# A change to a kernel

A Trainium2 kernel in raw Bass. Each change is traced through the code before it is run; then its result is given, and at the end why.

## The inputs

From the reference program:

~~~python
kernel_name = 'mk_rec_standalone_d1_rec_r8_e1a572'
~~~

The reference program's inputs, by name, type and shape:

~~~text
r_last_memory: float32 [2048, 64]
r_all_memory: float32 [2048, 50, 64]
r_seq_item: int32 [2048, 50]
L0_rec_Wr: float32 [64, 64]
L0_rec_Ur: float32 [64, 64]
L0_rec_Vr_w: float32 [64]
L0_rec_Vr_b: float32 []
~~~

## The kernel

This version passes the check below.

~~~python
from contextlib import ExitStack
import concourse.bass as bass
from concourse import mybir
F32 = mybir.dt.float32
BF16 = mybir.dt.bfloat16
I32 = mybir.dt.int32
ALU = mybir.AluOpType
ACT = mybir.ActivationFunctionType
AX = mybir.AxisListType
BATCH, SEQ, HID, ITEMS = 2048, 50, 64, 5000
P = 128
PAIR = 2 * SEQ
SUPERS = BATCH // (2 * P)
CHUNKS = PAIR // 2
GROUPS = -(-CHUNKS // 4)
RUN = 128
MAJORS = -(-ITEMS // RUN)
WHOLE = ITEMS // RUN
TAIL = ITEMS - WHOLE * RUN
ROWS = 2 * MAJORS
PARTS = 3
BATCH_PAIRS = 8
SLOTS = P // BATCH_PAIRS
UNIT = 4
NU = BATCH_PAIRS // UNIT
OUT_BANKS = 3
PLAIN = 16
LEAD = 11
AB = 4
STAGES = 4
HEAD = 7
HEAD_SLOT = SLOTS - HEAD
FIRST_LEAD = 6
CODES_SLOT = 1
SCORES_SLOT = GROUPS + 2 - HEAD
KINDS = 5
X_PIECES = ((0, 1), (1, 4), (4, 8), (8, GROUPS))
STORES = 3
def chunks_of(g):
    return range(4 * g, min(4 * g + 4, CHUNKS))
def pool_makes_a(j, i):
    return isinstance(j, int) and j in (0, SUPERS - 2, SUPERS - 1) and i % AB == AB - 1 and i < SLOTS - 1
def made_by_pool(j, i):
    if isinstance(j, int):
        return sum(pool_makes_a(*divmod(n, SLOTS)) for n in range(SLOTS * j + i))
    return made_by_pool(1, 0)
def count_a(j, i):
    return SLOTS * j + i - made_by_pool(j, i)
def softmax_slot(k, scatter):
    return SCORES_SLOT + k - (0 if scatter else 1)
def kind_of(g):
    return g % 2 if g < 6 else 2 if g == 6 else 3 + (g - 7) % 2
def group_at(j, slot, lag):
    at = slot - lag
    if -HEAD <= at < GROUPS - HEAD:
        s, g = j + 1, at + HEAD
    elif at >= HEAD_SLOT:
        s, g = j + 2, at - HEAD_SLOT
    else:
        return None
    if isinstance(j, int) and not 0 <= s < SUPERS:
        return None
    return s, g
def unit_before(i):
    if i >= OUT_BANKS:
        return i - OUT_BANKS
    units = NU * SLOTS
    return max(k for k in range(units) if k % OUT_BANKS == i) - units
def number(s, g):
    return GROUPS * s + g
def freed(s, g):
    return number(s, g) - (1 if g else 0)
def wait(eng, sem, value):
    if not isinstance(value, int) or value > 0:
        eng.wait_ge(sem, value)
def steps(eng, last, body, first=0):
    for j in range(first):
        body(j)
    with eng.Fori(first, last) as j:
        body(j)
    for j in range(last, SUPERS):
        body(j)
def build(nc, last_memory, all_memory, seq_item, Wr, Ur, Vr_w, Vr_b, out):
    x_dram = all_memory.rearrange("(t p r) s h -> t p (r s h)", p=P, r=2)
    last_dram = last_memory.rearrange("(t p r) h -> p t (r h)", p=P, r=2)
    item_dram = seq_item.rearrange("(t p r) s -> p t (r s)", p=P, r=2)
    out_rows = out.rearrange("(t i g r) n -> t i r g n", i=SLOTS, g=BATCH_PAIRS, r=2)
    with ExitStack() as ctx:
        def sb(name, shape, dt=F32):
            return ctx.enter_context(nc.sbuf_tensor(name, shape, dt))
        def bank(name):
            return ctx.enter_context(nc.psum_tensor(name, [P, 512], F32))
        def sem(name):
            return ctx.enter_context(nc.semaphore(name))
        ident = sb("ident", [P, P])
        w_nat = sb("w_nat", [HID, 3, HID])
        w_t = sb("w_t", [P, 2, HID])
        v_col = sb("v_col", [P, 1])
        v_w = sb("v_w", [P, 4, 32])
        vb_col = sb("vb_col", [P, 1])
        iota_a = sb("iota_a", [P, ROWS], BF16)
        iota_b = sb("iota_b", [P, RUN], BF16)
        last_in = sb("last_in", [P, SUPERS, P])
        last_nat = sb("last_nat", [P, SUPERS, 2, 2, HID])
        last_t = sb("last_t", [P, SUPERS, 2, P])
        item = sb("item", [P, SUPERS, PAIR], I32)
        it_f = sb("it_f", [P, SUPERS, PAIR])
        it_neg = sb("it_neg", [P, SUPERS, PAIR])
        it_code = sb("it_code", [P, SUPERS, PAIR])
        it_minor = sb("it_minor", [P, SUPERS, PAIR])
        codes2 = sb("codes2", [PAIR, SUPERS, 2, P, 2], BF16)
        x = sb("x", [P, PAIR * HID])
        xt = sb("xt", [P, KINDS, 2, 512])
        h = sb("h", [P, 2, 512])
        s_sb = sb("s_sb", [P, 512])
        sc = sb("sc", [P, PAIR])
        sc_max = sb("sc_max", [P, 2])
        sc_sub = sb("sc_sub", [P, PAIR])
        e = sb("e", [P, PAIR])
        e_sum = sb("e_sum", [P, 2])
        e_inv = sb("e_inv", [P, 2])
        prob = sb("prob", [P, PAIR])
        prob_t = sb("prob_t", [PAIR, P])
        rest1 = sb("rest1", [PAIR, P])
        rest2 = sb("rest2", [PAIR, P])
        ones = sb("ones", [PAIR, P])
        parts = sb("parts", [PAIR, PARTS, P], BF16)
        parts2 = sb("parts2", [PAIR, P, PARTS, 2], BF16)
        a_w = [sb(f"a_w{i}", [PAIR, BATCH_PAIRS, PARTS, ROWS], BF16) for i in range(AB)]
        oh = [sb(f"oh{i}", [PAIR, 2 * BATCH_PAIRS, ROWS], BF16) for i in range(PLAIN // 2)]
        b_w = [sb(f"b_w{i}", [PAIR, 2 * BATCH_PAIRS, RUN], BF16) for i in range(PLAIN // 2)]
        stage = [sb(f"stage{i}", [ROWS, BATCH_PAIRS, RUN]) for i in range(STAGES)]
        xt_ps = bank("xt_ps")
        a_ps = [bank(f"a_ps{i}") for i in range(2)]
        s_ps = bank("s_ps")
        misc_ps = bank("misc_ps")
        out_ps = [bank(f"out_ps{i}") for i in range(OUT_BANKS)]
        SETUP_BANKS = [*out_ps, misc_ps]
        zeroed = sem("zeroed")
        consts = sem("consts")
        w_loaded = sem("w_loaded")
        w_twice = sem("w_twice")
        v_loaded = sem("v_loaded")
        vb_loaded = sem("vb_loaded")
        last_loaded = sem("last_loaded")
        rest_loaded = sem("rest_loaded")
        item_loaded = sem("item_loaded")
        last_twice = sem("last_twice")
        v_ready = sem("v_ready")
        setup_ps = sem("setup_ps")
        setup_sb = sem("setup_sb")
        last_rest = sem("last_rest")
        item_step = sem("item_step")
        codes_ps = sem("codes_ps")
        codes_sb = sem("codes_sb")
        x_loaded = [sem(f"x_loaded{i}") for i in range(len(X_PIECES))]
        xt_full = sem("xt_full")
        xt_low = sem("xt_low")
        xt_high = sem("xt_high")
        first_filled = sem("first_filled")
        fill_0 = sem("fill_0")
        fill_1 = sem("fill_1")
        a_full = sem("a_full")
        h_ready = sem("h_ready")
        h_used = sem("h_used")
        s_ready = sem("s_ready")
        st_full = sem("st_full")
        softmax_step = sem("softmax_step")
        e_ready = sem("e_ready")
        pt_full = sem("pt_full")
        pt_ready = sem("pt_ready")
        part_step = sem("part_step")
        spread = sem("spread")
        oh_ready = sem("oh_ready")
        ab_ready = sem("ab_ready")
        a_by_pool = sem("a_by_pool")
        out_full = sem("out_full")
        out_ready = sem("out_ready")
        stored = [sem(f"stored{i}") for i in range(STAGES)]
        block = ctx.enter_context(nc.Block())
        def make_a(eng, j, i, done):
            n = SLOTS * j + i
            pairs = slice(BATCH_PAIRS * i, BATCH_PAIRS * (i + 1))
            half = slice(BATCH_PAIRS * (i % 2), BATCH_PAIRS * (i % 2 + 1))
            eng.wait_ge(oh_ready, n + 1)
            eng.wait_ge(out_full, NU * (n + 1 + PLAIN - AB))
            shape = (PAIR, BATCH_PAIRS, PARTS, ROWS // 2, 2)
            plain = oh[i % PLAIN // 2][:, half, :].rearrange("k g (m a) -> k g m a", a=2).unsqueeze(2)\
                .to_broadcast(shape)
            weight = parts2[:, pairs, :, :].unsqueeze(3).to_broadcast(shape)
            eng.tensor_tensor(a_w[i % AB][:, :, :, :].rearrange("k g c (m a) -> k g c m a", a=2), plain, weight,
                              ALU.mult).then_inc(done, 1)
        def first_fill(tile, half, copied):
            part = slice(HID * (1 - half), HID * (2 - half))
            return (xt[part, tile, half, :].rearrange("p (c q) -> p c q", q=P),
                    copied[part, 0:P].unsqueeze(1).to_broadcast((HID, 4, P)))
        @block.sync
        def _(sp):
            def load_x(s, piece):
                g0, g1 = X_PIECES[piece]
                lo, hi = 4 * g0 * P, min(4 * g1, CHUNKS) * P
                sp.dma_start(x[:, lo:hi], x_dram[s, :, lo:hi]).then_inc(x_loaded[piece], 16)
            def reload_x(s, piece):
                if isinstance(s, int) and s >= SUPERS:
                    return
                sp.wait_ge(xt_full, number(s - 1, X_PIECES[piece][1]))
                load_x(s, piece)
            def fill_last(s, row):
                for half in range(2):
                    part = slice(HID * (1 - half), HID * (2 - half))
                    def copy(tile, c0, c1, r, done):
                        dst = xt[part, tile, half, c0 * P:c1 * P].rearrange("p (c q) -> p c q", q=P)
                        src = last_t[part, s, r, :].unsqueeze(1).to_broadcast((HID, c1 - c0, P))
                        sp.dma_start(dst, src).then_inc(done, 16)
                    if row == 0:
                        if not isinstance(s, int) or s > 0:
                            copy(0, 0, 4, 0, fill_0)
                            copy(1, 0, 4, 0, fill_0)
                        copy(2, 0, 1, 0, fill_0)
                        copy(2, 1, 4, 1, fill_0)
                    else:
                        copy(3, 0, 4, 1, fill_1)
                        copy(4, 0, 4, 1, fill_1)
            def refill_last(s, row):
                if isinstance(s, int) and s >= SUPERS:
                    return
                sp.wait_ge(a_full, number(s - 1, GROUPS if row else 7))
                if isinstance(s, int) and s == 1:
                    sp.wait_ge(last_rest, len(SETUP_BANKS))
                fill_last(s, row)
            def body(j, scatter=True, slots=range(SLOTS)):
                for slot in slots:
                    for at, s in ((slot, j + 2), (slot - SLOTS, j + 3)):
                        for piece, (_, end) in enumerate(X_PIECES):
                            if at == end - HEAD:
                                reload_x(s, piece)
                        if at == 8 - HEAD:
                            refill_last(s, 0)
                        if at == GROUPS + 1 - HEAD:
                            refill_last(s, 1)
                    if scatter:
                        buf = slot % STAGES
                        sp.wait_ge(out_ready, OUT_BANKS + NU * (SLOTS * j + slot + 1))
                        for r in range(2):
                            rows = out_rows[j, slot, r, :, 0:WHOLE * RUN].rearrange("g (m c) -> m g c", c=RUN)
                            sp.dma_start(rows, stage[buf][MAJORS * r:MAJORS * r + WHOLE, :, :])\
                              .then_inc(stored[buf], 16)
                        sp.dma_start(out_rows[j, slot, :, :, WHOLE * RUN:ITEMS],
                                     stage[buf][WHOLE:ROWS:MAJORS, :, 0:TAIL]).then_inc(stored[buf], 16)
            for k, w in enumerate((Ur, Wr)):
                sp.dma_start(w_nat[:, k, :], w).then_inc(w_loaded, 16)
            sp.dma_start(last_in[:, 0, :], last_dram[:, 0, :]).then_inc(last_loaded, 16)
            load_x(0, 0)
            load_x(0, 1)
            for r in range(2):
                sp.dma_start(v_col[HID * r:HID * (r + 1), :], Vr_w.rearrange("(h a) -> h a", a=1))\
                  .then_inc(v_loaded, 16)
            sp.dma_start(item[:, :, :], item_dram).then_inc(item_loaded, 16)
            sp.dma_start(last_in[:, 1:SUPERS, :], last_dram[:, 1:SUPERS, :]).then_inc(rest_loaded, 16)
            load_x(0, 2)
            sp.wait_ge(setup_sb, 2)
            fill_last(0, 0)
            fill_last(0, 1)
            sp.dma_start(vb_col[:, :], Vr_b.rearrange("(b a) -> b a", a=1).to_broadcast((P, 1)))\
              .then_inc(vb_loaded, 16)
            load_x(0, 3)
            body(-2, scatter=False, slots=range(HEAD_SLOT, SLOTS))
            body(-1, scatter=False)
            steps(sp, SUPERS - 3, body)
            for buf in range(STAGES):
                sp.wait_ge(stored[buf], 16 * STORES * SUPERS * (SLOTS // STAGES))
        @block.gpsimd
        def _(pool):
            pool.memset(v_w[:, :, :], 0.0).then_inc(zeroed, 1)
            pool.memset(ident[:, :], 0.0).then_inc(consts, 1)
            pool.wait_ge(consts, 1)
            pool.affine_select(out=ident[:, :], in_=ident[:, :], compare_op=ALU.not_equal, fill=1.0, base=0,
                               pattern=[[-1, P]], channel_multiplier=1).then_inc(consts, 1)
            pool.memset(ones[:, :], 1.0)
            pool.iota(iota_a[:, :], pattern=[[1, ROWS]], base=0, channel_multiplier=0,
                      allow_small_or_imprecise_dtypes=True)
            pool.iota(iota_b[:, :], pattern=[[1, RUN]], base=0, channel_multiplier=0,
                      allow_small_or_imprecise_dtypes=True).then_inc(consts, 1)
            def body(j):
                s = j + 1
                if isinstance(s, int) and s >= SUPERS:
                    return
                pool.wait_ge(pt_ready, s + 1)
                wait(pool, spread, s)
                pool.tensor_tensor(parts[:, 0, :], prob_t[:, :], ones[:, :], ALU.mult).then_inc(part_step, 1)
                pool.wait_ge(part_step, 5 * s + 1)
                pool.tensor_tensor(rest1[:, :], prob_t[:, :], parts[:, 0, :], ALU.subtract).then_inc(part_step, 1)
                pool.wait_ge(part_step, 5 * s + 2)
                pool.tensor_tensor(parts[:, 1, :], rest1[:, :], ones[:, :], ALU.mult).then_inc(part_step, 1)
                pool.wait_ge(part_step, 5 * s + 3)
                pool.tensor_tensor(rest2[:, :], rest1[:, :], parts[:, 1, :], ALU.subtract).then_inc(part_step, 1)
                pool.wait_ge(part_step, 5 * s + 4)
                pool.tensor_tensor(parts[:, 2, :], rest2[:, :], ones[:, :], ALU.mult).then_inc(part_step, 1)
            def body_and_a(j):
                pool.wait_ge(spread, j + 1)
                for i in range(SLOTS):
                    if i == SLOTS - AB:
                        body(j)
                    if pool_makes_a(j, i):
                        make_a(pool, j, i, a_by_pool)
            pool.wait_ge(consts, 3)
            body(-1)
            body_and_a(0)
            with pool.Fori(1, SUPERS - 2) as j:
                body(j)
            for j in range(SUPERS - 2, SUPERS):
                body_and_a(j)
        @block.scalar
        def _(act):
            act.wait_ge(setup_ps, 1)
            act.activation(w_t[:, :, :], misc_ps[:, 0:P], ACT.Copy).then_inc(setup_sb, 1)
            act.wait_ge(setup_ps, 2)
            act.activation(last_t[:, 0, :, :], a_ps[0][:, 0:2 * P], ACT.Copy).then_inc(setup_sb, 1)
            for half in range(2):
                dst, src = first_fill(0, half, a_ps[0])
                act.activation(dst, src, ACT.Copy).then_inc(first_filled, 1)
            def copy_last(k):
                first = 1 + 2 * k
                n = min(2, SUPERS - first)
                act.wait_ge(setup_ps, 3 + k)
                act.activation(last_t[:, first:first + n, :, :], SETUP_BANKS[k][:, 0:2 * n * P], ACT.Copy)\
                   .then_inc(last_rest, 1)
            def body(j, scatter=True, slots=range(SLOTS)):
                s = j + 1
                chain = not isinstance(s, int) or 0 <= s < SUPERS
                for slot in slots:
                    if not scatter and 0 <= (k := slot - CODES_SLOT) < SUPERS // 2:
                        act.wait_ge(codes_ps, k + 1)
                        act.activation(codes2[:, 2 * k:2 * k + 2, :, :, :].rearrange("k t c q a -> k (t c q) a"),
                                       out_ps[k % OUT_BANKS][0:PAIR, :].unsqueeze(2).to_broadcast((PAIR, 4 * P, 2)),
                                       ACT.Copy).then_inc(codes_sb, 1)
                    if (at := group_at(j, slot, 2)) is not None:
                        g, n = at[1], len(chunks_of(at[1])) * P
                        act.wait_ge(a_full, number(*at) + 1)
                        wait(act, h_used, freed(*at))
                        act.activation(h[:, g % 2, 0:n], a_ps[g % 2][:, 0:n], ACT.Tanh).then_inc(h_ready, 1)
                    if (at := group_at(j, slot, 0)) is not None:
                        g, n = at[1], len(chunks_of(at[1])) * P
                        act.wait_ge(xt_full, number(*at) + 1)
                        wait(act, a_full, freed(*at))
                        act.activation(xt[0:HID, kind_of(g), 0, 0:n], xt_ps[0:HID, 0:n], ACT.Copy)\
                           .then_inc(xt_low, 1)
                        if scatter:
                            act.activation(xt[HID:P, kind_of(g), 1, 0:n], xt_ps[HID:P, 0:n], ACT.Copy)\
                               .then_inc(xt_high, 1)
                    if not scatter and j == -2 and 0 <= slot - HEAD_SLOT - 3 < len(SETUP_BANKS):
                        copy_last(slot - HEAD_SLOT - 3)
                    if chain and slot == SCORES_SLOT:
                        act.wait_ge(h_used, number(s, GROUPS))
                        if not scatter:
                            act.wait_ge(vb_loaded, 16)
                        wait(act, st_full, s)
                        act.activation(s_sb[:, :], s_ps[:, :], ACT.Identity, bias=vb_col[:, 0:1]).then_inc(s_ready, 1)
                    if chain and slot == softmax_slot(2, scatter):
                        act.wait_ge(softmax_step, 6 * s + 3)
                        act.activation(e[:, :], sc_sub[:, :], ACT.Exp).then_inc(e_ready, 1)
                    if chain and slot == softmax_slot(3, scatter):
                        act.wait_ge(pt_full, s + 1)
                        wait(act, part_step, 5 * s)
                        act.activation(prob_t[:, :], misc_ps[0:PAIR, 0:P], ACT.Copy).then_inc(pt_ready, 1)
                    if scatter:
                        buf = slot % STAGES
                        wait(act, stored[buf], 16 * STORES * ((SLOTS // STAGES) * j + slot // STAGES))
                        for u in range(NU):
                            act.wait_ge(out_full, NU * PLAIN + NU * (SLOTS * j + slot) + u + 1)
                            act.activation(stage[buf][:, UNIT * u:UNIT * (u + 1), :],
                                           out_ps[(NU * slot + u) % OUT_BANKS][0:ROWS, 0:UNIT * RUN],
                                           ACT.Copy).then_inc(out_ready, 1)
            body(-2, scatter=False, slots=range(HEAD_SLOT, SLOTS))
            body(-1, scatter=False)
            act.wait_ge(codes_sb, SUPERS // 2)
            act.sem_inc(out_ready, OUT_BANKS)
            steps(act, SUPERS - 2, body, first=1)
        @block.vector
        def _(dve):
            def item_math(k):
                f, t = it_f[:, :, :], it_neg[:, :, :]
                if k == 0:
                    dve.wait_ge(item_loaded, 16)
                    dve.tensor_copy(f, item[:, :, :]).then_inc(item_step, 1)
                    return
                dve.wait_ge(item_step, k)
                if k == 1:
                    ins = dve.tensor_scalar(t, f, 0.0, float(ITEMS), ALU.is_lt, ALU.mult)
                elif k == 2:
                    ins = dve.tensor_tensor(f, f, t, ALU.add)
                elif k == 3:
                    ins = dve.tensor_scalar(f, f, -1.0, float(MAJORS * RUN), ALU.max, ALU.min)
                elif k == 4:
                    ins = dve.tensor_scalar(t, f, 1.0 / RUN, -(RUN - 1) / (2.0 * RUN), ALU.mult, ALU.add)
                elif k == 5:
                    ins = dve.tensor_scalar(t, t, ROUND, None, ALU.add)
                elif k == 6:
                    ins = dve.tensor_scalar(t, t, -ROUND, 0.0, ALU.add, ALU.max)
                elif k == 7:
                    ins = dve.tensor_scalar(t, t, float(MAJORS - 1), None, ALU.min)
                elif k == 8:
                    flat = "p t q -> p (t q)"
                    ins = dve.scalar_tensor_tensor(it_minor[:, :, :].rearrange(flat), t.rearrange(flat), -float(RUN),
                                                   f.rearrange(flat), ALU.mult, ALU.add)
                else:
                    assert k == ITEM_STEPS - 1
                    dve.tensor_copy(it_code[:, :, 0:SEQ], t[:, :, 0:SEQ])
                    ins = dve.tensor_scalar(it_code[:, :, SEQ:PAIR], t[:, :, SEQ:PAIR], float(MAJORS), None, ALU.add)
                ins.then_inc(item_step, 1)
            def softmax_head(s):
                dve.wait_ge(st_full, s + 1)
                wait(dve, softmax_step, 6 * s)
                for t in range(4):
                    for_j = 4 if t < 3 else 1
                    for_c = 4 if t < 3 else 2
                    src = misc_ps[:, :].rearrange("p (c j m) -> p j c m", c=4, j=4)
                    dst = sc[:, 32 * t:32 * t + 8 * for_j if t < 3 else PAIR]
                    ins = dve.tensor_copy(dst.rearrange("p (j c m) -> p j c m", j=for_j, c=for_c),
                                          src[:, 0:for_j, 0:for_c, 2 * t:2 * t + 2])
                ins.then_inc(softmax_step, 1)
                by_row = lambda ap: ap[:, :].rearrange("p (r s) -> p r s", r=2)
                dve.wait_ge(softmax_step, 6 * s + 1)
                dve.tensor_reduce(sc_max[:, :], by_row(sc), AX.X, ALU.max).then_inc(softmax_step, 1)
                dve.wait_ge(softmax_step, 6 * s + 2)
                dve.tensor_tensor(by_row(sc_sub), by_row(sc), sc_max[:, :].unsqueeze(2).to_broadcast((P, 2, SEQ)),
                                  ALU.subtract).then_inc(softmax_step, 1)
            def softmax_tail(s):
                by_row = lambda ap: ap[:, :].rearrange("p (r s) -> p r s", r=2)
                dve.wait_ge(e_ready, s + 1)
                dve.tensor_reduce(e_sum[:, :], by_row(e), AX.X, ALU.add).then_inc(softmax_step, 1)
                dve.wait_ge(softmax_step, 6 * s + 4)
                dve.reciprocal(e_inv[:, :], e_sum[:, :]).then_inc(softmax_step, 1)
                dve.wait_ge(softmax_step, 6 * s + 5)
                wait(dve, pt_full, s)
                dve.tensor_tensor(by_row(prob), by_row(e), e_inv[:, :].unsqueeze(2).to_broadcast((P, 2, SEQ)),
                                  ALU.mult).then_inc(softmax_step, 1)
            def spread_parts(s):
                dve.wait_ge(part_step, 5 * (s + 1))
                wait(dve, ab_ready, count_a(s, 0))
                if isinstance(s, int) and s > 0 and made_by_pool(s, 0) > made_by_pool(s - 1, 0):
                    dve.wait_ge(a_by_pool, made_by_pool(s, 0))
                dve.tensor_copy(parts2[:, :, :, :],
                                parts[:, :, :].rearrange("k c q -> k q c").unsqueeze(3)
                                .to_broadcast((PAIR, P, PARTS, 2))).then_inc(spread, 1)
                dve.wait_ge(spread, s + 1)
            def make_plain(s, i):
                n = SLOTS * s + i
                pairs = slice(BATCH_PAIRS * i, BATCH_PAIRS * (i + 2))
                kg = (PAIR, 2 * BATCH_PAIRS)
                dve.wait_ge(out_full, NU * (n + 2))
                two = "k (m a) -> k m a"
                ib = iota_b[0:PAIR, :].rearrange(two, a=2).unsqueeze(1).to_broadcast((*kg, RUN // 2, 2))
                minor = codes2[:, s, 1, pairs, :].unsqueeze(2).to_broadcast((*kg, RUN // 2, 2))
                dve.tensor_tensor(b_w[i % PLAIN // 2][:, :, :].rearrange("k g (m a) -> k g m a", a=2), ib, minor,
                                  ALU.is_equal)
                ia = iota_a[0:PAIR, :].rearrange(two, a=2).unsqueeze(1).to_broadcast((*kg, ROWS // 2, 2))
                code = codes2[:, s, 0, pairs, :].unsqueeze(2).to_broadcast((*kg, ROWS // 2, 2))
                dve.tensor_tensor(oh[i % PLAIN // 2][:, :, :].rearrange("k g (m a) -> k g m a", a=2), ia, code,
                                  ALU.is_equal).then_inc(oh_ready, 2)
            def last_twice_over(first, last):
                for r in range(2):
                    ins = dve.tensor_copy(last_nat[:, first:last, r, :, :],
                                          last_in[:, first:last, HID * r:HID * (r + 1)].unsqueeze(2)
                                          .to_broadcast((P, last - first, 2, HID)))
                ins.then_inc(last_twice, 1)
            def place_v():
                dve.wait_ge(zeroed, 1)
                dve.wait_ge(v_loaded, 2 * 16)
                for t in range(4):
                    for half in range(2):
                        rows = slice(HID * half, HID * (half + 1))
                        ins = dve.tensor_copy(v_w[rows, t, 2 * t + half:2 * t + half + 1], v_col[rows, 0:1])
                ins.then_inc(v_ready, 1)
            def body(j, scatter=True, slots=range(SLOTS)):
                s = j + 1
                chain = not isinstance(s, int) or 0 <= s < SUPERS
                for slot in slots:
                    if not scatter and (at := group_at(j, slot, 0)) is not None:
                        g, n = at[1], len(chunks_of(at[1])) * P
                        dve.wait_ge(xt_full, number(*at) + 1)
                        wait(dve, a_full, freed(*at))
                        dve.tensor_copy(xt[HID:P, kind_of(g), 1, 0:n], xt_ps[HID:P, 0:n]).then_inc(xt_high, 1)
                    if not scatter and j == -2:
                        if slot == HEAD_SLOT + 1:
                            place_v()
                        if slot == HEAD_SLOT + 2:
                            dve.wait_ge(rest_loaded, 16)
                            last_twice_over(1, SUPERS)
                        for k in range(2 * (slot - HEAD_SLOT - 2), 2 * (slot - HEAD_SLOT - 1)):
                            if 0 <= k < ITEM_STEPS:
                                item_math(k)
                    if scatter:
                        if not pool_makes_a(j, slot):
                            make_a(dve, j, slot, ab_ready)
                    if not scatter:
                        if j == -1 and slot == CODES_SLOT + 1:
                            dve.wait_ge(codes_sb, 1)
                        ahead = SLOTS + slot - CODES_SLOT - 1
                        makes = j == -1 and SLOTS <= ahead < SLOTS + FIRST_LEAD and ahead % 2 == 0
                    else:
                        ahead = slot + LEAD
                        makes = ahead % 2 == 0
                        if isinstance(j, int) and j == 0 and FIRST_LEAD + 2 * slot <= ahead:
                            ahead, makes = FIRST_LEAD + 2 * slot, True
                        if isinstance(j, int) and j == SUPERS - 2 and slot == SLOTS - 1:
                            makes = False
                        if isinstance(j, int) and j == SUPERS - 1:
                            ahead = slot + LEAD - 5
                            makes = ahead in (10, 12, 14)
                    if makes and ahead < SLOTS:
                        make_plain(j, ahead)
                    elif makes and chain:
                        make_plain(s, ahead - SLOTS)
                    if chain and slot == softmax_slot(2, scatter):
                        softmax_head(s)
                    if chain and slot == softmax_slot(3, scatter):
                        softmax_tail(s)
                    if chain and slot == (SLOTS - 1 if scatter else min(SLOTS - 1, SCORES_SLOT + 5)):
                        spread_parts(s)
            dve.wait_ge(w_loaded, 2 * 16)
            dve.tensor_copy(w_nat[:, 2, :], w_nat[:, 0, :]).then_inc(w_twice, 1)
            dve.wait_ge(last_loaded, 16)
            last_twice_over(0, 1)
            dve.wait_ge(setup_sb, 2)
            for half in range(2):
                dst, src = first_fill(1, half, last_t[:, 0, 0, :])
                dve.tensor_copy(dst, src).then_inc(first_filled, 1)
            body(-2, scatter=False, slots=range(HEAD_SLOT, SLOTS))
            dve.wait_ge(consts, 3)
            body(-1, scatter=False)
            dve.wait_ge(codes_sb, SUPERS // 2)
            steps(dve, SUPERS - 2, body, first=1)
        @block.tensor
        def _(pe):
            def transpose(dst, src):
                return pe.transpose(dst, src, ident[0:src.shape[0], 0:src.shape[0]])
            def transpose_last():
                pe.wait_ge(last_twice, 2)
                pe.wait_ge(setup_sb, 1)
                for k, ps in enumerate(SETUP_BANKS):
                    for q in range(2 * min(2, SUPERS - 1 - 2 * k)):
                        ins = transpose(ps[:, q * P:(q + 1) * P], last_nat[:, 1 + 2 * k + q // 2, q % 2, :, :])
                    ins.then_inc(setup_ps, 1)
            def body(j, scatter=True, slots=range(SLOTS)):
                s = j + 1
                chain = not isinstance(s, int) or 0 <= s < SUPERS
                for slot in slots:
                    if not scatter and 0 <= (n := slot - CODES_SLOT) < SUPERS // 2:
                        ps = out_ps[n % OUT_BANKS]
                        pe.wait_ge(item_step, ITEM_STEPS)
                        pe.wait_ge(last_rest, len(SETUP_BANKS))
                        if n >= OUT_BANKS:
                            pe.wait_ge(codes_sb, n - OUT_BANKS + 1)
                        for k, codes in enumerate((it_code, it_minor) * 2):
                            ins = transpose(ps[0:PAIR, k * P:(k + 1) * P], codes[:, 2 * n + k // 2, :])
                        ins.then_inc(codes_ps, 1)
                    if (at := group_at(j, slot, 3)) is not None:
                        g, n = at[1], len(chunks_of(at[1])) * P
                        if not scatter and at == (0, 0):
                            pe.wait_ge(v_ready, 1)
                        pe.wait_ge(h_ready, number(*at) + 1)
                        if g == 0:
                            wait(pe, s_ready, at[0])
                        strip = slice(32 * (g % 4), 32 * (g % 4) + 32)
                        pe.matmul(s_ps[strip, 0:n], v_w[:, g // 4, :], h[:, g % 2, 0:n], start=g < 4,
                                  stop=g + 4 >= GROUPS, skip_group_check=True).then_inc(h_used, 1)
                    if (at := group_at(j, slot, 0)) is not None:
                        g = at[1]
                        for piece, (g0, _) in enumerate(X_PIECES):
                            if g == g0:
                                pe.wait_ge(x_loaded[piece], 16 * (at[0] + 1))
                        wait(pe, xt_low, number(*at))
                        wait(pe, xt_high, number(*at))
                        for k, c in enumerate(chunks_of(g)):
                            ins = transpose(xt_ps[:, k * P:(k + 1) * P], x[:, c * P:(c + 1) * P])
                        ins.then_inc(xt_full, 1)
                    if (at := group_at(j, slot, 1)) is not None:
                        g, n = at[1], len(chunks_of(at[1])) * P
                        if not scatter and at == (0, 0):
                            pe.wait_ge(setup_sb, 2)
                            pe.wait_ge(first_filled, 4)
                        pe.wait_ge(xt_low, number(*at) + 1)
                        pe.wait_ge(xt_high, number(*at) + 1)
                        if kind_of(g) <= 2:
                            if scatter or at[0] > 0 or g == 6:
                                pe.wait_ge(fill_0, 16 * (8 * at[0] + 4))
                        else:
                            pe.wait_ge(fill_1, 16 * 4 * (at[0] + 1))
                        wait(pe, h_ready, freed(*at))
                        for half in range(2):
                            ins = pe.matmul(a_ps[g % 2][HID * half:HID * (half + 1), 0:n], w_t[:, half, :],
                                            xt[:, kind_of(g), half, 0:n], start=True, stop=True)
                        ins.then_inc(a_full, 1)
                    if not scatter and j == -2 and slot == HEAD_SLOT + 2:
                        transpose_last()
                    if chain and slot == SCORES_SLOT + 1:
                        pe.wait_ge(s_ready, s + 1)
                        wait(pe, pt_ready, s)
                        for c in range(4):
                            ins = transpose(misc_ps[:, c * P:(c + 1) * P], s_sb[:, c * P:(c + 1) * P])
                        ins.then_inc(st_full, 1)
                    if chain and slot == softmax_slot(3, scatter):
                        pe.wait_ge(softmax_step, 6 * s + 6)
                        transpose(misc_ps[0:PAIR, 0:P], prob[:, :]).then_inc(pt_full, 1)
                    if scatter:
                        if pool_makes_a(j, slot):
                            pe.wait_ge(a_by_pool, made_by_pool(j, slot + 1))
                            pe.wait_ge(oh_ready, SLOTS * j + slot + 1)
                        else:
                            pe.wait_ge(ab_ready, count_a(j, slot) + 1)
                        for u in range(NU):
                            unit = NU * slot + u
                            pe.wait_ge(out_ready, OUT_BANKS + NU * SLOTS * j + unit_before(unit) + 1)
                            for q in range(UNIT):
                                pair = UNIT * u + q
                                for part in range(PARTS):
                                    ins = pe.matmul(out_ps[unit % OUT_BANKS][0:ROWS, q * RUN:(q + 1) * RUN],
                                                    a_w[slot % AB][:, pair, part, :],
                                                    b_w[slot // 2][:, BATCH_PAIRS * (slot % 2) + pair, :],
                                                    start=part == 0, stop=part == PARTS - 1)
                            ins.then_inc(out_full, 1)
            pe.wait_ge(consts, 2)
            pe.wait_ge(w_twice, 1)
            for k in range(2):
                ins = transpose(misc_ps[:, k * HID:(k + 1) * HID], w_nat[:, k:k + 2, :])
            ins.then_inc(setup_ps, 1)
            pe.wait_ge(last_twice, 1)
            for r in range(2):
                ins = transpose(a_ps[0][:, r * P:(r + 1) * P], last_nat[:, 0, r, :, :])
            ins.then_inc(setup_ps, 1)
            pe.sem_inc(out_full, NU * PLAIN)
            body(-2, scatter=False, slots=range(HEAD_SLOT, SLOTS))
            body(-1, scatter=False)
            pe.wait_ge(codes_sb, SUPERS // 2)
            steps(pe, SUPERS - 2, body, first=1)
ROUND = 1.5 * 2.0 ** 23
ITEM_STEPS = 10
def kernel(**inputs):
    import numpy as np
    import concourse.bacc as bacc
    from concourse.bass_utils import run_bass_kernel_spmd
    nc = bacc.Bacc("TRN2", target_bir_lowering=False, num_devices=1)
    names = ["r_last_memory", "r_all_memory", "r_seq_item", "L0_rec_Wr", "L0_rec_Ur", "L0_rec_Vr_w", "L0_rec_Vr_b"]
    arrays, args = {}, []
    for name in names:
        a = np.ascontiguousarray(inputs[name])
        if a.ndim == 0:
            a = a.reshape(1)
        arrays[name] = a
        args.append(nc.dram_tensor(name, a.shape, mybir.dt.from_np(a.dtype), kind="ExternalInput").ap())
    out = nc.dram_tensor("out", (BATCH, ITEMS), F32, kind="ExternalOutput").ap()
    build(nc, *args, out)
    r = run_bass_kernel_spmd(nc, [arrays], core_ids=[0])
    return r.results[0]["out"]
~~~

## The check

Each version is built for the chip and then run in the instruction-level simulator with its race detector on. The run must end, and the outputs must be finite and agree with the reference within bounds. A version can fail by a data race, a semaphore race, a deadlock, NaN or inf, wrong values, a read of memory that it has not written, or a refusal by the build. The simulator fills memory that was never written with NaN and refuses most reads of bytes that still belong to an earlier tile.

## Change 1, to the kernel above

~~~diff
--- before.py
+++ after.py
@@ -25,7 +25,7 @@
 NU = BATCH_PAIRS // UNIT
 OUT_BANKS = 3
 PLAIN = 16
-LEAD = 11
+LEAD = 9
 AB = 4
 STAGES = 4
 HEAD = 7
~~~

### Trace

1. The diff has one hunk: `LEAD = 11` becomes `LEAD = 9`. `LEAD` is read only in the Vector `body`: `ahead = slot + LEAD`, the j == 0 comparison `FIRST_LEAD + 2 * slot <= ahead`, and `ahead = slot + LEAD - 5` for the last super. It therefore decides when `make_plain` writes `oh[0..7]` and `b_w[0..7]` and raises `oh_ready` by 2. No shape, bank or allocation changes.

2. Constants: SUPERS = 2048 / 256 = 8, SLOTS = 16, NU = 2, PLAIN = 16, AB = 4. One `make_plain(s, i)` covers slots i and i+1 and fills buffer i // 2. So 8 calls per super and 64 in all are needed, taking `oh_ready` to 128, which the last `make_a` (n = 127) awaits through `eng.wait_ge(oh_ready, n + 1)`.

3. Prologue, j = -1: `ahead = 16 + slot - 2`, kept when 16 <= ahead < 22 and even. Slots 2, 4, 6 make super 0's i = 0, 2, 4. `oh_ready` = 6. `LEAD` plays no part here.

4. j = 0: the override holds while 6 + 2·slot <= slot + 9, so for slots 0 to 3, giving 6, 8, 10, 12. Slot 4 gives 13, odd, nothing. Slots 5, 7, ..., 15 give 14, 16, ..., 24. Does the handover leave a hole? No: 12 at slot 3, then 14 at slot 5. The super ends with super 1 made through i = 8.

5. Middle trip, Fori j = 1..5: odd slots give 10, 12, 14, 16, ..., 24. The first, 10, follows the earlier 24 - 16 = 8. Each trip makes eight calls, and each slot's plain is made before its `make_a`.

6. Could the smaller lead overwrite a buffer too soon? `dve.wait_ge(out_full, NU * (n + 2))` with a starting credit of 32 requires matmul slots through n - 15 to be finished, precisely the previous users of buffer i // 2. This wait does not depend on `LEAD`, and making later only makes it easier to meet. That line closes the overwrite question, for Pool readers too, since PE waits on `a_by_pool` before the matmul.

7. j = 6: slots 1, 3, 5 give 10, 12, 14 of super 6; slots 7, 9, 11, 13 give 16, 18, 20, 22, which is super 7's i = 0, 2, 4, 6. Slot 15 would give 24 (i = 8), but `if ... j == SUPERS - 2 and slot == SLOTS - 1: makes = False` drops it. With 11, slot 13 had already given 24, and the dropped one was 26 (i = 10). At the end of j = 6, `oh_ready` = 112 + 8 = 120.

8. j = 7: `ahead = slot + 9 - 5 = slot + 4`, and `makes = ahead in (10, 12, 14)`. Slots 6, 8, 10 make i = 10, 12, 14. Slot 4 gives 8, which is not in the tuple. Is i = 8 of super 7 made anywhere? Steps 7 and 8 list every call: it is not. The final `oh_ready` is 120 + 6 = 126.

9. Waits in super 7: slot 8 (n = 120) awaits 121; slot 6's call brought 122, so it passes and multiplies stale `oh[4]` from super 6. Slot 9 awaits 122, met. Slot 10 awaits 123, met by 124 from slot 8. Slot 11 is Pool's and awaits 124, met. Slots 12 and 13 await 125 and 126, met after slot 10's call. Slot 14 (14 % 4 = 2, Vector's) awaits 127. Only Vector increments `oh_ready`, and nothing further in its program does: 126 is final. Vector stops for ever.

10. Followers: PE at slot 14 waits for `ab_ready`, Scalar for `out_full`, and sync for `out_ready`. None can proceed, so the run cannot end.

11. Is there a race first? The stale reads of `oh[4]` and `b_w[4]` touch bytes written a super earlier, already covered by lower `oh_ready` values and not rewritten afterwards. They are ordered, initialised and finite. `oh_ready` has one incrementing engine, so its waits stay unambiguous.

12. Weighing: the missing `make_plain(7, 8)` first puts stale one-hots into slots 8 and 9, which would be wrong values, but the outputs can be compared only once the run ends. The wait for 127 against a final 126 is certain on every schedule. The forecast is a hang on Vector at j = 7, slot 14.

Verdict before the run: it deadlocks (chance of passing: 2 in 100).

### Result

The version deadlocked.

~~~text
DeadlockException: Deadlock detected!
simulate(): machine quiescent with 7 timeline(s) still parked — deadlock:
  The program has branches, so an instruction said to be still to come may never run.
  Core 0: DVE is stuck at I-2456 (EventSemaphore, just before kernel.py:191): oh_ready (Sem138) is 126 and must be >= 127. Everything found on this core that adds to it has run; DVE I-2448 (TensorTensor, kernel.py:459) is the last in program order.
  Core 0: ACT is stuck at I-1770 (Activation, kernel.py:371): out_full (Sem141) is 284 and must be >= 285. PE I-5139 (Matmult, kernel.py:618) would add 1, but comes 12 instructions after I-5127, where PE is stuck; 3 more instructions would add to it.
  Core 0: SP is stuck at I-749 (DMACopy, kernel.py:246): out_ready (Sem142) is 255 and must be >= 257. ACT I-1770 (Activation, kernel.py:371) would add 1, but ACT is stuck at it; 3 more instructions would add to it.
  Core 0: PL is stuck at I-5194 (EventSemaphore, just after kernel.py:191): barrier_Pool_Activation_PE_DVE_SP_gather (Sem96) is 0 and must be >= 4. SP I-5191 (Drain) would add 1, but comes 9 instructions after I-749, where SP is stuck; 3 more instructions would add to it.
  Core 0: PE is stuck at I-5127 (EventSemaphore, just before kernel.py:618): ab_ready (Sem139) is 117 and must be >= 118. DVE I-2457 (TensorTensor, kernel.py:191) would add 1, but comes 1 instruction after I-2456, where DVE is stuck; 1 more instruction would add to it.
~~~

## Trying a fix

Steps 7 to 9 already found it: `make_plain(7, 8)` is never called, so `oh_ready` ends at 126 and DVE's wait at kernel.py:191 needs 127. A repair must supply that call before slot 8; the last super's tuple can, with `ahead` 8 at slot 4.

~~~diff
--- before.py
+++ after.py
@@ -508,5 +508,5 @@
                         if isinstance(j, int) and j == SUPERS - 1:
                             ahead = slot + LEAD - 5
-                            makes = ahead in (10, 12, 14)
+                            makes = ahead in (8, 10, 12, 14)
                     if makes and ahead < SLOTS:
                         make_plain(j, ahead)
~~~

Slots 4, 6, 8 and 10 of super 7 now make i = 8, 10, 12 and 14, so `oh_ready` goes from 120 to 128, ahead of every `make_a`. The new call waits for `out_full` 244, meaning matmul slots through 105, long reached by slot 116 on Vector; it closes no cycle. Buffer 4 is rewritten only after its super 6 readers. No space changes, and the other handovers are complete, so little risk remains. Chance of passing: 96 in 100.

The patched version passed the check.

The run confirms that adding 8 to the tuple cures the fault with `LEAD = 9` kept whole. By the code there are now 64 `make_plain` calls and a final `oh_ready` of 128. The only wait that the edit adds is the one inside the restored call, for `out_full` 244. It does not show how far Vector runs ahead, and the patched version was not run on a chip. Dropping the `makes = False` case for slot 15 of j = 6 would, by the code, supply the same call; no run tested that. "Ahead of every `make_a`" holds as each call preceding the slots that it serves.

## Why change 1 failed

A wait above a semaphore's final value never ends when the semaphore is only incremented, as `oh_ready` is here. The rule comes from the code and the message. Before the change, `LEAD = 11` protected these lines: slot 13 of j = 6 made i = 8, the dropped call of slot 15 was i = 10, and the tuple supplied it. A chip would hang too by the same count (not run). Lowering the wait alone would leave `oh[4]` and `b_w[4]` stale.

The trace in hindsight. The forecast was right. Steps 7 and 8 decided it by listing the calls; step 9 gave the parked slot and both semaphore values, and the result bears out the hang of step 10. The stale reads in steps 9 and 11 follow from the code but the message does not show them, since the run never reached a comparison of values. The patched version makes i = 8 of super 7 before slot 8, so it does not have that second fault either.

To carry over. When a lookahead constant changes in a kernel whose last iterations use hard-coded cases such as `ahead in (10, 12, 14)`, list every producer call over the last two iterations and compare the semaphore's final value with the largest wait. Check also that each slot's own call comes before its use, since a count can be met by a later call, as at slots 8 and 9 here.
